# A change to a kernel

A Trainium2 kernel in raw Bass. Each change is traced through the code before it is run; then its result is given, and at the end why.

## The inputs

From the reference program:

~~~python
kernel_name = 'mk_conv_attn_hybrid_d2_conv_nchw768_r2_1fb899'
~~~

The reference program's inputs, by name, type and shape:

~~~text
x: float32 [8, 384, 32, 32]
L0_conv_conv_w: float32 [384, 412]
L0_conv_conv_b: float32 [384]
L1_attn_Wq: float32 [384, 384]
L1_attn_Wk: float32 [384, 384]
L1_attn_Wv: float32 [384, 384]
L1_attn_Wo: float32 [384, 384]
L1_attn_bo: float32 [384]
L1_ffn_in_weight: float32 [1536, 384]
L1_ffn_in_bias: float32 [1536]
L1_ffn_out_weight: float32 [1536, 384]
~~~

## The kernel

This version passes the check below. Parts that the changes do not touch are left out, as marked.

~~~python
from contextlib import ExitStack
import concourse.bass as bass
from concourse import mybir
F32 = mybir.dt.float32
F16 = mybir.dt.float16
ALU = mybir.AluOpType
ACT = mybir.ActivationFunctionType
AX_X = mybir.AxisListType.X
C = 384
NPIX = 1024
P = 128
KC = C // P
ROW = 32
BANK = 512
HALVES = NPIX // BANK
WSCALE = 256.0
PARTS = [(0, 0), (0, 1), (1, 0)]
def wait(eng, sem, value):
    if isinstance(value, int) and value <= 0:
        return
    eng.wait_ge(sem, value)
def wait_both(eng, first, second):
    ready = [(s, v if isinstance(v, int) else eng.to_reg(v)) for s, v in (first, second)]
# ... lines 24 to 32 left out
    def sem(self, name):
        return self.ctx.enter_context(self.nc.semaphore(f"{self.prefix}_{name}"))
def one_column(tile):
    return tile[:, :].rearrange("p (b c) -> p b c", c=ROW)[:, :, 0]
def over_columns(column):
    return column[:, :, None].broadcast_to([P, BANK // ROW, ROW])
# ... lines 39 to 54 left out
def conv_stage(nc, x_in, w_main, w_corr, group_mean, masks, selectors, corr_start, out, n_images):
    EPS = 1e-5
    NORM_EPS = 1e-12
    WINDOW = (PAD + 1) * ROW
    PADDED = NPIX + PAD * ROW
# ... lines 60 to 64 left out
    with ctx:
        N = Names(nc, ctx, "a")
# ... lines 67 to 71 left out
        mask = N.sb("mask", [P, KINDS + 1, ROW])
# ... lines 73 to 88 left out
        inv_col = N.sb("inv_col", [P, BANK // ROW])
# ... lines 90 to 102 left out
        shifted = [N.sem(f"shifted{p}") for p in range(2)]
# ... lines 104 to 129 left out
        def real(i):
            return not isinstance(i, int) or 0 <= i < n_images
# ... lines 132 to 141 left out
        def dmas(i, p, n=1):
            return 16 * n * ((i - p) // 2 + 1) if isinstance(i, int) else 8 * n * (i - p + 2)
        @block.sync
        def _(sp):
# ... lines 146 to 156 left out
            def step(s, p):
# ... lines 158 to 161 left out
                if real(s - 1):
                    wait_both(sp, (chi_ready, 2 * s), (clo_ready, s))
                    for n, (dr, dc) in enumerate(FORWARD):
                        d = dr * ROW + dc
                        sp.dma_start(cs[q][BACK + n:BACK + n + 2 * CB + 1:CB, d:NPIX],
                                     cs[q][n:n + 2 * CB + 1:CB, 0:NPIX - d]).then_inc(shifted[q], 16)
# ... lines 168 to 181 left out
        def _(pe):
# ... lines 183 to 189 left out
            def correlate(h):
                for r in range(h * BANK // ROW, (h + 1) * BANK // ROW):
                    n = 0
                    for a, b in PARTS:
                        for k in range(KC):
                            last = nc.tensor.matmul(
                                gram[:, r * ROW:(r + 1) * ROW],
                                fn[a][:, k, r * ROW:r * ROW + WINDOW],
                                fn[b][:, k, r * ROW:(r + 1) * ROW], start=n == 0, stop=n == 8)
# ... lines 199 to 214 left out
            def convolve(i, p):
                if isinstance(i, int) and i == 0:
# ... lines 217 to 219 left out
                pe.wait_ge(shifted[p], dmas(i, p, NF))
# ... lines 221 to 260 left out
        def _(dve):
# ... lines 262 to 267 left out
            def weights():
# ... lines 269 to 271 left out
                nc.vector.tensor_scalar(h, stage_w[:, :], WSCALE, None, ALU.mult).then_inc(set_up, 1)
                nc.vector.tensor_scalar(wc[0:NC + 1, :], stage_c[:, :], WSCALE, None, ALU.mult
                                        ).then_inc(set_up, 1)
                dve.wait_ge(set_up, 6)
                nc.vector.scalar_tensor_tensor(l, stage_w[:, :], WSCALE, h, ALU.mult,
                                               ALU.subtract).then_inc(set_up, 1)
                nc.vector.tensor_copy(wc[CB:CB + NC + 1, :], wc[0:NC + 1, :]).then_inc(set_up, 1)
                nc.vector.scalar_tensor_tensor(wc[2 * CB:2 * CB + NC + 1, :], stage_c[:, :], WSCALE,
                                               wc[0:NC + 1, :], ALU.mult, ALU.subtract
                                               ).then_inc(set_up, 1)
            def keep_shifts(i, h):
                dve.wait_ge(gram_ready, 2 * i + 1 + h)
                for kind in range(KINDS + 1):
                    last = nc.vector.tensor_tensor(
                        picked[:, kind, half(h)].rearrange("p (r c) -> p r c", c=ROW),
                        gram[:, half(h)].rearrange("p (r c) -> p r c", c=ROW),
                        mask[:, kind, None, :].broadcast_to([P, BANK // ROW, ROW]), ALU.mult)
# ... lines 289 to 300 left out
            def unit_features(i, p, n):
                if n < KC:
                    dve.wait_ge(clamped, INVERSE * (2 * i + 2))
                    nc.vector.tensor_tensor(sq[:, n, :], f[p][:, n, :], nrm[:, :], ALU.mult
# ... lines 305 to 311 left out
            def evict(i, p, n):
# ... lines 313 to 316 left out
                nc.vector.scalar_tensor_tensor(ob[p][:, j, half(h)], conv[n % 2][:, :], 1.0 / WSCALE,
                                               ob[p][:, j, half(h)], ALU.mult, ALU.add
# ... lines 319 to 328 left out
            def within_groups(i):
# ... lines 330 to 335 left out
                nc.vector.tensor_tensor(ev[:, :], dm[:, :], dm[:, :], ALU.mult).then_inc(spread, 1)
                dve.wait_ge(spread, 3 * i + 2)
                nc.vector.tensor_tensor(ev[:, :], ev[:, :], mv[:, :, 1], ALU.add).then_inc(spread, 1)
            def features(i, p):
# ... lines 340 to 343 left out
                for k in range(KC):
                    nc.vector.tensor_scalar(f[p][:, k, :], x[p][:, k, :], gm[:, k:k + 1],
                                            rs[:, k:k + 1], ALU.subtract, ALU.mult
                                            ).then_inc(f_ready, 1)
            def step(s, p):
# ... lines 349 to 360 left out
                if isinstance(s, int) and s == -1:
# ... lines 362 to 376 left out
        def _(act):
            def step(s, p):
                q = 1 - p
                if real(s + 1):
# ... lines 381 to 386 left out
                    for k in range(KC):
                        act.wait_ge(fn_ready, KC * (s + 1) + k + 1)
                        nc.scalar.activation(fn[0][:, k, 0:NPIX], sq[:, k, :], ACT.Copy
# ... lines 390 to 395 left out
                if real(s + 1):
                    wait(act, conv_ready, EV * s)
                    for k in range(KC):
                        nc.scalar.activation(fs[q][0][:, k, :], f[q][:, k, :], ACT.Copy
# ... lines 400 to 407 left out
                if real(s):
                    act.wait_ge(corr_ready, 2 * s + 2)
                    wait(act, conv_ready, EV * (s - 1))
                    nc.scalar.activation(cs[p][0:BACK, :], corr[0:BACK, :], ACT.Copy
                                         ).then_inc(chi_ready, 1)
                    act.wait_ge(chi_ready, 2 * s + 1)
                    nc.scalar.activation(cs[p][2 * CB:2 * CB + BACK, :], cs[p][0:BACK, :], ACT.Copy
# ... lines 415 to 425 left out
                    nc.gpsimd.tensor_tensor(sqs[:, :], sq[:, 0, :], sq[:, 1, :], ALU.add
                                            ).then_inc(folded, 1)
                    pool.wait_ge(folded, 2 * (s + 2) + 1)
                    pool.wait_ge(squared, KC * (s + 3))
                    nc.gpsimd.tensor_tensor(sqs[:, :], sqs[:, :], sq[:, 2, :], ALU.add
                                            ).then_inc(folded, 1)
                if real(s + 1):
                    for k in range(KC):
                        pool.wait_ge(fhi_ready, KC * (s + 1) + k + 1)
                        nc.gpsimd.tensor_tensor(fs[q][1][:, k, :], f[q][:, k, :], fs[q][0][:, k, :],
                                                ALU.subtract).then_inc(flo_ready, 1)
            steps(nc.gpsimd, step)
def conv_constants():
    import numpy as np
    group = C // 32
    of = np.arange(C) // group
    mean = (of[:, None] == of[None, :]).astype(np.float32) / np.float32(group)
    mean = mean.reshape(KC, P, KC, P).transpose(1, 0, 2, 3).reshape(P, KC * KC, P)
    masks = np.zeros((P, KINDS + 1, ROW), np.float32)
    sel = np.zeros((P, KINDS + 1, BACK), np.float32)
    for dr in range(PAD + 1):
        for q in range(ROW):
            for kind in range(KINDS):
                col = q - forward_column(kind, dr)
                if 0 <= col < ROW:
                    masks[dr * ROW + q, kind, col] = 1
                sel[dr * ROW + q, kind, FORWARD.index((dr, forward_column(kind, dr)))] = 1
            if dr == 0:
                masks[q, KINDS, q] = 1
                sel[q, KINDS, NF:BACK] = 1
    start = np.zeros((3 * CB, NPIX), np.float16)
    start[NC] = 1
    start[2 * CB + NC] = 1
    return {"group_mean": np.ascontiguousarray(mean), "masks": masks, "selectors": sel, "corr_start": start}
def corr_weight_rows():
    left = list(enumerate(REFERENCE_SHIFTS))
    rows = []
    for shift in CORR_ROWS:
        at = next(n for n, (_, s) in enumerate(left) if s == shift)
        rows.append(left.pop(at)[0])
    return rows
def attention_stage(nc, x_in, w_q, w_k, w_v, w_o, b_o, identity, out, n_images):
    HEAD = 32
    HG = P // HEAD
    GROUPS = KC
    IU = 24
    BLOCKS = IU // 2
    QUERIES = NPIX // 4
    WAVES = 2 * IU
    AHEAD = 8
    FILLS = 2 * HG
    NST = 2
    TILES = NPIX // P
    SCALE = HEAD ** -0.5
    EPS = 1e-5
    INVERSE = 3
    NORMED = 4
    NQKV = 6 * GROUPS
# ... lines 484 to 490 stand in the diff
        N = Names(nc, ctx, "b")
        ws = [[N.sb(f"w{n}{s}", [P, KC, C], F16) for s in range(2)] for n in "qkvo"]
        bo = N.sb("bo", [P, KC])
        mean_w = N.sb("mean_w", [P, P])
        ones = N.sb("ones", [P, HEAD])
        xl = N.sb("xl", [P, KC, NPIX])
        xs = [N.sb(f"xs{h}", [P, BANK]) for h in range(HALVES)]
        std = xs
        std_turned = N.sb("std_turned", [P, BANK])
        std_col = N.sb("std_col", [P, BANK // ROW])
        power = N.sb("power", [P, BANK // ROW])
        z = [N.sb(f"z{s}", [P, KC, NPIX], F16) for s in range(2)]
        staged = [[[N.sb(f"staged{e}{n}{s}", [P, NPIX], F16) for s in range(2)] for n in "qk"]
                  for e in range(2)]
        vstaged = N.sb("vstaged", [P, TILES, P])
        qst = [N.sb(f"qst{g}", [P, HG, NPIX], F16) for g in range(GROUPS)]
        kst = [N.sb(f"kst{g}", [P, HG, NPIX], F16) for g in range(GROUPS)]
        v = [N.sb(f"v{g}", [P, TILES, P]) for g in range(GROUPS)]
        mxp = [N.sb(f"mxp{e}", [P, 2, HG, HALVES]) for e in range(2)]
        top = N.sb("top", [P, ROW])
        top_turned = N.sb("top_turned", [P, ROW])
        shift = N.sb("shift", [2 * HG, P], F16)
        ex = [[[N.sb(f"ex{p}{e}{s}", [P, BANK]) for s in range(HG)] for e in range(2)]
              for p in range(2)]
        pair = [[N.sb(f"pair{p}{s}", [P, BANK]) for s in range(HG)] for p in range(2)]
        pvs = N.sb("pvs", [P, BANK])
        inv = N.sb("inv", [P, QUERIES])
        inv_col = N.sb("inv_col", [P, QUERIES // ROW])
        ao = [N.sb(f"ao{s}", [P, KC, NPIX], F16) for s in range(2)]
        ot = N.sb("ot", [P, BANK])
        xr = N.sb("xr", [P, KC, NPIX])
        room = [t[:, :, :].rearrange("p k n -> p (k n)") for t in (xr, ao[0], ao[1])]
        room = [room[0]] + [t.bitcast(F32) for t in room[1:]]
        stage_w = [room[0][:, 0:KC * C], room[0][:, KC * C:2 * KC * C], room[1][:, 0:KC * C],
                   room[2][:, 0:KC * C]]
        mx = N.ps("mx", [P, HG, BANK])
        st = [N.ps(f"st{e}", [P, BANK]) for e in range(NST)]
        pj = N.ps("pj", [P, BANK])
        pv = N.ps("pv", [P, BANK])
        w_loaded = [N.sem(f"w_loaded{n}") for n in "qkvo"]
        w_high = N.sem("w_high")
        w_low = N.sem("w_low")
        c_loaded = N.sem("c_loaded")
        const_set = N.sem("const_set")
        rows_set = N.sem("rows_set")
        power_set = N.sem("power_set")
        x_loaded = N.sem("x_loaded")
        x_folded = N.sem("x_folded")
        sq_folded = N.sem("sq_folded")
        mean_ready = N.sem("mean_ready")
        centred = N.sem("centred")
        squared = N.sem("squared")
        var_ready = N.sem("var_ready")
        inv_ready = N.sem("inv_ready")
        z_ready = N.sem("z_ready")
        zhi_ready = N.sem("zhi_ready")
        zlo_ready = N.sem("zlo_ready")
        proj_ready = N.sem("proj_ready")
        hi_staged = N.sem("hi_staged")
        lo_staged = N.sem("lo_staged")
        v_staged = N.sem("v_staged")
        stacked = [N.sem(f"stacked{g}") for g in range(GROUPS)]
# ... lines 553 to 558 stand in the diff
        pair_ready = N.sem("pair_ready")
        pv_ready = N.sem("pv_ready")
        sum_ready = N.sem("sum_ready")
        pv_moved = N.sem("pv_moved")
        sum_inverted = N.sem("sum_inverted")
        att_ready = N.sem("att_ready")
        ahi_ready = N.sem("ahi_ready")
        alo_ready = N.sem("alo_ready")
        o_ready = N.sem("o_ready")
        o_moved = N.sem("o_moved")
        o_added = N.sem("o_added")
        r_loaded = N.sem("r_loaded")
        stored = N.sem("stored")
        block = ctx.enter_context(nc.Block())
        def schedule(eng, prologue, unit, epilogue):
            last = n_images - 1
            prologue()
            for u in range(FIRST):
                unit(0, u, out_proj=False, norm=True)
            with eng.Fori(0, last - 1) as b:
                for u in range(FIRST, IU):
                    unit(b, u, load=True)
                for u in range(FIRST):
                    unit(b + 1, u)
            for u in range(FIRST, IU):
                unit(last - 1, u)
            for u in range(FIRST):
                unit(last, u, norm=False)
            for u in range(FIRST, IU):
                unit(last, u, norm=False, qkv=False)
            epilogue(last)
        def in_prologue(m):
            return isinstance(m, int) and m == 0
        def bank_of(m, i):
            return pv if in_prologue(m) and i % 2 else pj
        def stat_bank(m, h):
            return st[h] if isinstance(m, int) and m == 1 else bank_of(m, h)
        def square_scratch(m):
            return ot if in_prologue(m) else std_turned
        V_UNITS = [FIRST + 6 * g + 4 + part for g in range(GROUPS) for part in range(2)]
        VAR_AT = V_UNITS[2:4]
        MEAN_AT = ((V_UNITS[0], 1), (V_UNITS[1] + 2, 0))
        WHOLE = {V_UNITS[0]: 0, V_UNITS[1]: 1, V_UNITS[1] + 2: 1, VAR_AT[0]: 0, VAR_AT[1]: 0}
        CENTRE_FROM = (5, 1)
        def has_wave(b, h):
            return not (isinstance(b, int) and b == n_images - 1 and h + AHEAD >= WAVES)
        def before(b, u, lag):
            return (b, u - lag) if u >= lag else (b - 1, IU + u - lag)
        def lagging(b, u, lag):
            return not (isinstance(b, int) and b == 0 and u < lag)
        @block.sync
        def _(sp):
            def load_x(m):
                wait(sp, zlo_ready, 6 * m)
                sp.dma_start(xl[:, :, :], image_tile(x_in, m)).then_inc(x_loaded, 16)
            def load_r(b):
                wait(sp, stored, 16 * b)
                sp.dma_start(xr[:, :, :], image_tile(x_in, b)).then_inc(r_loaded, 16)
            def stack(m, g, piece):
                e = g % 2
                units_before = IU * (m - 1) + IU // GROUPS * (g + 1)
                if piece == PIECES:
                    wait_both(sp, (v_staged, 6 * m + 2 * g + 2), (pv_ready, 2 * units_before))
                    sp.dma_start(v[g][:, :, :], vstaged[:, :, :]).then_inc(stacked[g], 16)
                    return
                part = piece // 2
                if piece == 0:
                    wait_both(sp, (exp_ready, FILLS * units_before), (lo_staged, 12 * m + 4 * g + 2))
                else:
                    sp.wait_ge(lo_staged, 12 * m + 4 * g + 2 * part + 2)
                dst, parts = ((qst, (0, 1, 0)), (kst, (0, 0, 1)))[part]
                for h in range(piece % 2 * HG // 2, (piece % 2 + 1) * HG // 2):
                    low, high = [r for r in range(4) if r != h and r != (0 if h == HG - 1 else HG - 1)]
                    for r, s in zip((h, low, high), parts):
                        sp.dma_start(dst[g][r * HEAD:(r + 1) * HEAD, h, :],
# ... lines 634 to 640 stand in the diff
                    sp.dma_start(qst[g][3 * HEAD:3 * HEAD + 1, 0:HG - 1, q:q + P],
                                 shift[w * HG:w * HG + HG - 1, :]).then_inc(row_loaded[x % 2], 16)
                sp.dma_start(qst[g][0:1, HG - 1, q0:q0 + QUERIES], shift[HG - 1:2 * HG:HG, :]
                             ).then_inc(row_loaded[x % 2], 16)
            def prologue():
                load_x(0)
                for n, w in enumerate((w_q, w_k, w_v, w_o)):
                    sp.dma_start(stage_w[n].rearrange("p (k n) -> p k n", k=KC),
                                 w.rearrange("(k p) n -> p k n", p=P)).then_inc(w_loaded[n], 16)
                sp.dma_start(bo[:, :], b_o).then_inc(c_loaded, 16)
                load_x(1)
                for piece in range(PIECES + 1):
                    stack(0, 0, piece)
                for piece in range(PIECES + 1):
                    stack(0, 1, piece)
                sp.wait_ge(w_low, 4)
                load_r(0)
                sp.wait_ge(rows_set, 4 * GROUPS)
                load_rows(0, 0)
                for piece in range(PIECES + 1):
                    stack(0, 2, piece)
            def unit(b, u, qkv=True):
                if u <= PIECES and not in_prologue(b):
                    stack(b, 2, u)
                if 8 <= u <= 8 + PIECES and qkv:
                    stack(b + 1, 0, u - 8)
                if 16 <= u <= 16 + PIECES and qkv:
                    stack(b + 1, 1, u - 16)
                if u % 2 == 0 and has_wave(b, 2 * u - 1):
                    load_rows(*((b, u // 2 + 1) if u < IU - 2 else (b + 1, 0)))
            def epilogue(b):
                sp.wait_ge(o_added, 6 * (b + 1))
                sp.dma_start(image_tile(out, b), xr[:, :, :]).then_inc(stored, 16)
                sp.wait_ge(stored, 16 * (b + 1))
            last = n_images - 1
            prologue()
            for u in range(FIRST):
                unit(0, u)
            with sp.Fori(0, last - 1) as b:
                for u in range(FIRST, IU):
                    unit(b, u)
                    if u == FIRST:
                        load_x(b + 2)
                for u in range(FIRST):
                    unit(b + 1, u)
                sp.wait_ge(o_added, 6 * b + 6)
                sp.dma_start(image_tile(out, b), xr[:, :, :]).then_inc(stored, 16)
                load_r(b + 1)
            for u in range(FIRST, IU):
                unit(last - 1, u)
            for u in range(FIRST):
                unit(last, u)
            sp.wait_ge(o_added, 6 * last)
            sp.dma_start(image_tile(out, last - 1), xr[:, :, :]).then_inc(stored, 16)
            load_r(last)
            for u in range(FIRST, IU):
                unit(last, u, qkv=False)
            epilogue(last)
        @block.tensor
        def _(pe):
# ... lines 701 to 715 left out
            def project(m, i):
                g, kind, part = i // 6, (i % 6) // 2, i % 2
                if in_prologue(m) and i % 2 == 0 and g == 0:
# ... lines 719 to 747 left out
            def out_project(b, i):
                take(pj, o_moved, 6 * b + i + 1)
                done = BLOCKS * (b + 1) - (2 if i < KC else 0)
# ... lines 751 to 761 left out
            def scores(b, u, e, s):
                x, kh = u // 2, u % 2
                g, q0 = x // 4, x % 4 * QUERIES
                n = HG * e + s
                depth = P if s == HG - 1 else 3 * HEAD + 1
                if kh == 0 and n == 0:
                    pe.wait_ge(row_loaded[x % 2], ROWS * (BLOCKS // 2 * b + x // 2 + 1))
                wait(pe, exp_ready, FILLS * (IU * b + u) + n + 1 - NST)
# ... lines 770 to 776 left out
            def wave(b, h):
                number = WAVES * b + h + AHEAD
                x, w = (h + AHEAD) // 4, (h + AHEAD) % 4
                image, x = (b, x) if x < BLOCKS else (b + 1, x - BLOCKS)
# ... lines 781 to 784 left out
                for s in range(HG):
# ... lines 786 to 790 left out
            def weigh_values(b, u, e):
                x, kh = u // 2, u % 2
                unit_no = IU * b + u
                g = x // 4
                pe.wait_ge(exp_ready, FILLS * unit_no + HG * (e + 1))
                if kh == 0 and e == 0:
                    wait(pe, pv_moved, BLOCKS * b + x)
                    if x % 4 == 0:
                        pe.wait_ge(stacked[g], STACKED * (b + 1))
                for j in range(2):
                    kt = 4 * kh + 2 * e + j
                    for s in range(HG):
# ... lines 803 to 808 left out
            def weigh_sums(b, u, e):
                kh = u % 2
                pe.wait_ge(pair_ready, HG * (IU * b + u + 1))
                for s in range(HG):
# ... lines 813 to 835 left out
            def unit(b, u, out_proj=True, norm=True, qkv=True, load=False):
# ... lines 837 to 846 left out
                for e in range(2):
# ... lines 848 to 857 left out
                    if pieces[0][1]:
                        if pieces[0][0] == 0:
                            if u == FIRST:
                                pe.wait_ge(exp_ready, FILLS * (IU * b + u) + 1)
# ... lines 862 to 876 left out
                    if has_wave(b, 2 * u + e):
                        wave(b, 2 * u + e)
            def epilogue(b):
                for u, e in ((IU - 2, 1), (IU - 1, 0), (IU - 1, 1)):
                    weigh_values(b, u, e)
                    weigh_sums(b, u, e)
                for i in range(6):
                    out_project(b, i)
                    out_part(b, i, 0, 9)
            schedule(nc.tensor, prologue, unit, epilogue)
        @block.vector
        def _(dve):
            def centre(m, h, k):
                at = slice(h * BANK, (h + 1) * BANK)
                dve.wait_ge(mean_ready, 2 * m + h + 1)
                nc.vector.tensor_tensor(xl[:, k, at], xl[:, k, at], stat_bank(m, h)[:, :],
                                        ALU.subtract).then_inc(centred, 1)
            def invert_std(m, h, step):
                at = NORMED * (2 * m + h)
                if step == 0:
                    dve.wait_ge(var_ready, 2 * m + h + 1)
                    if not in_prologue(m):
                        dve.wait_ge(sq_folded, 4 * m + 4)
                    nc.vector.transpose(std_turned[:, :], stat_bank(m, h)[:, :]).then_inc(inv_ready, 1)
                    dve.wait_ge(inv_ready, at + 1)
                    nc.vector.tensor_scalar(std_col[:, :], one_column(std_turned), EPS, None, ALU.add
                                            ).then_inc(inv_ready, 1)
                if step == 2:
                    dve.wait_ge(inv_ready, at + 3)
                    nc.vector.transpose(std[h][:, :], over_columns(std_col)).then_inc(inv_ready, 1)
            def normalise(m, h, k):
                at = slice(h * BANK, (h + 1) * BANK)
                dve.wait_ge(inv_ready, NORMED * (2 * m + h + 1))
                dve.wait_ge(squared, 3 * (2 * m + h + 1))
                nc.vector.tensor_tensor(xl[:, k, at], xl[:, k, at], std[h][:, :], ALU.mult
                                        ).then_inc(z_ready, 1)
            def z_low(m, h, k):
                at = slice(h * BANK, (h + 1) * BANK)
                dve.wait_ge(zhi_ready, 6 * m + 3 * h + k + 1)
                nc.vector.tensor_tensor(z[1][:, k, at], xl[:, k, at], z[0][:, k, at],
                                        ALU.subtract).then_inc(zlo_ready, 1)
            def stage_low(m, i):
                g, kind, part = i // 6, (i % 6) // 2, i % 2
                if kind == 2:
                    return
                dve.wait_ge(hi_staged, 12 * m + 4 * g + 2 * kind + part + 1)
                hi, lo = staged[g % 2][kind]
                at = slice(part * BANK, (part + 1) * BANK)
                nc.vector.scalar_tensor_tensor(lo[:, at], bank_of(m, i)[:, :], 1.0 / WSCALE, hi[:, at],
                                               ALU.mult, ALU.subtract).then_inc(lo_staged, 1)
            def take_wave(b, h):
                number = WAVES * b + h + AHEAD
                x, w = (h + AHEAD) // 4, (h + AHEAD) % 4
                dve.wait_ge(mx_ready, number + 1)
                nc.vector.reduce_max(mxp[x % 2][:, w // 2, :, w % 2], mx[:, :, :], AX_X
                                     ).then_inc(mx_taken, 1)
                if w == 3:
                    block_no = BLOCKS * b + x
                    dve.wait_ge(mx_taken, number + 1)
                    nc.vector.reduce_max(top[:, 0:2 * HG],
# ... lines 937 to 951 stand in the diff
                    dve.wait_ge(pv_moved, BLOCKS * b + x + 1)
                    nc.vector.transpose(inv[:, :], pvs[:, QUERIES:BANK]).then_inc(sum_inverted, 1)
                if step == 1:
                    dve.wait_ge(sum_inverted, at + 1)
                    nc.vector.reciprocal(inv_col[:, :], inv[:, :].rearrange("p (b c) -> p b c", c=ROW)[:, :, 0]
                                         ).then_inc(sum_inverted, 1)
                if step == 2:
                    dve.wait_ge(sum_inverted, at + 2)
                    nc.vector.transpose(inv[:, :], inv_col[:, :, None].broadcast_to([P, QUERIES // ROW, ROW])
                                        ).then_inc(sum_inverted, 1)
            def attended(b, x):
                dve.wait_ge(sum_inverted, INVERSE * (BLOCKS * b + x + 1))
                nc.vector.tensor_tensor(pvs[:, 0:QUERIES], pvs[:, 0:QUERIES], inv[:, :], ALU.mult
                                        ).then_inc(att_ready, 1)
            NORMALISE = ((18, 6), (19, 1), (19, 2), (20, 6), (21, 1), (22, 5))
            def prologue():
                nc.vector.memset(top[:, :], 0.0).then_inc(const_set, 1)
                nc.vector.memset(mean_w[:, :], 1.0 / C)
                nc.vector.memset(ones[:, :], 1.0).then_inc(const_set, 1)
                def weight_low(n):
                    dve.wait_ge(w_high, n + 1)
                    h, l = (t[:, :, :].rearrange("p k n -> p (k n)") for t in ws[n])
                    nc.vector.scalar_tensor_tensor(l, stage_w[n], WSCALE, h, ALU.mult,
                                                   ALU.subtract).then_inc(w_low, 1)
                for h in range(HALVES):
                    for k in range(KC):
                        centre(0, h, k)
                weight_low(0)
                for step in range(INVERSE):
                    invert_std(0, 0, step)
                for k in range(KC):
                    normalise(0, 0, k)
                weight_low(1)
                for step in range(INVERSE):
                    invert_std(0, 1, step)
                for k in range(KC):
                    z_low(0, 0, k)
                for k in range(KC):
                    normalise(0, 1, k)
                weight_low(2)
                for k in range(KC):
                    z_low(0, 1, k)
                weight_low(3)
                for i in range(NQKV):
                    stage_low(0, i)
                    if i in (7, 8):
                        for k in range(KC):
                            centre(1, i - 7, k)
                    if i in (14, 15):
                        for step in range(INVERSE):
                            invert_std(1, i - 14, step)
                    if NQKV - AHEAD <= i < NQKV - 1:
                        take_wave(0, i - NQKV)
                for h in range(HALVES):
                    for k in range(KC):
                        normalise(1, h, k)
            def unit(b, u, out_proj=True, norm=True, qkv=True, load=False):
                def beside(n):
# ... lines 1010 to 1021 left out
                    if load and (u, n) in ((VAR_AT[1], 7), (VAR_AT[1] + 1, 5)):
                        invert_std(b + 2, 1, 2 * (u - VAR_AT[1]))
                    if load and (u, n) in NORMALISE:
                        normalise(b + 2, *divmod(NORMALISE.index((u, n)), KC))
                    if norm and u < 2 * KC and n == (1 if u % 2 else 5):
                        z_low(b + 1, u // KC, u % KC)
                for n in range(8):
                    if n % 4 == 0 and has_wave(b, 2 * u + n // 4 - 1):
                        take_wave(b, 2 * u + n // 4 - 1)
                    beside(n)
            def epilogue(b):
                attended(b, BLOCKS - 2)
                for step in range(INVERSE):
                    invert_sum(b, BLOCKS - 1, step)
                attended(b, BLOCKS - 1)
            schedule(nc.vector, prologue, unit, epilogue)
        @block.scalar
        def _(act):
            def square(m, h, k):
                act.wait_ge(centred, KC * (2 * m + h) + k + 1)
                wait(act, sq_folded, 4 * m + 2 * h + max(k - 1, 0))
                if k == 1 and not in_prologue(m):
                    act.wait_ge(inv_ready, 2 * NORMED * m)
                into = xs[h] if k == 0 else square_scratch(m)
                nc.scalar.activation(into[:, :], xl[:, k, h * BANK:(h + 1) * BANK], ACT.Square
                                     ).then_inc(squared, 1)
            def z_high(m, h, k):
                act.wait_ge(z_ready, 6 * m + 3 * h + k + 1)
                wait(act, proj_ready, NQKV * m)
                at = slice(h * BANK, (h + 1) * BANK)
                nc.scalar.activation(z[0][:, k, at], xl[:, k, at], ACT.Copy).then_inc(zhi_ready, 1)
            def stage_high(m, i):
                g, kind, part = i // 6, (i % 6) // 2, i % 2
                act.wait_ge(proj_ready, NQKV * m + i + 1)
                if i % 6 == 0:
                    if g == 2:
                        act.wait_ge(stacked[0], STACKED * (m + 1))
                    else:
                        wait(act, stacked[2 if g == 0 else 1], STACKED * m)
                if i % 6 == 4:
                    if g == 0:
                        wait(act, stacked[2], STACKED * m)
                    else:
                        act.wait_ge(stacked[g - 1], STACKED * (m + 1))
                if kind == 2:
                    nc.scalar.activation(vstaged[:, 4 * part:4 * part + 4, :],
                                         bank_of(m, i)[:, :].rearrange("p (t n) -> p t n", n=P), ACT.Copy,
                                         scale=1.0 / WSCALE).then_inc(v_staged, 1)
                else:
                    at = slice(part * BANK, (part + 1) * BANK)
                    nc.scalar.activation(staged[g % 2][kind][0][:, at], bank_of(m, i)[:, :], ACT.Copy,
                                         scale=1.0 / WSCALE).then_inc(hi_staged, 1)
            def exponential(b, u, e, s):
                unit_no = IU * b + u
                n = HG * e + s
                if lagging(b, u, 2):
                    act.wait_ge(pv_ready, 2 * (unit_no - 2) + e + 1)
                    act.wait_ge(pair_ready, HG * (unit_no - 2) + s + 1)
# ... lines 1080 to 1085 stand in the diff
                wait(act, alo_ready, block_no)
                wait(act, ahi_ready, block_no)
                nc.scalar.activation(pvs[:, :], pv[:, :], ACT.Copy).then_inc(pv_moved, 1)
            def attended_high(b, x):
                g, q0 = x % BLOCKS // 4, x % 4 * QUERIES
                act.wait_ge(att_ready, BLOCKS * b + x + 1)
                nc.scalar.activation(ao[0][:, g, q0:q0 + QUERIES], pvs[:, 0:QUERIES], ACT.Copy
                                     ).then_inc(ahi_ready, 1)
            def move_out(b, i):
                act.wait_ge(o_ready, 6 * b + i + 1)
                if i:
                    act.wait_ge(o_added, 6 * b + i)
                nc.scalar.activation(ot[:, :], pj[:, :], ACT.Identity, bias=bo[:, i % KC:i % KC + 1],
                                     scale=1.0 / WSCALE).then_inc(o_moved, 1)
            def prologue():
                act.wait_ge(c_loaded, 16)
                def weight_high(n):
                    act.wait_ge(w_loaded[n], 16)
                    nc.scalar.activation(ws[n][0][:, :, :].rearrange("p k n -> p (k n)"), stage_w[n],
                                         ACT.Copy, scale=WSCALE).then_inc(w_high, 1)
                for k in range(KC):
                    square(0, 0, k)
                weight_high(0)
                for k in range(KC):
                    square(0, 1, k)
                weight_high(1)
                for k in range(KC):
                    z_high(0, 0, k)
                weight_high(2)
                for k in range(KC):
                    z_high(0, 1, k)
                weight_high(3)
                for i in range(NQKV):
                    stage_high(0, i)
                    if i in (8, 10):
                        square(1, i // 2 - 4, 0)
# ... lines 1122 to 1127 stand in the diff
                        h, step = u // 2 - 6, u % 2
                        if n in (1, 5) and (step == 0 or n == 1):
                            square(b + 2, h, 2 * step + n // 5)
                    if norm and u in (0, 2, 4) and n in (1, 5):
                        z_high(b + 1, *divmod(u + n // 5, KC))
                    if qkv and u >= FIRST and n == {None: 6, 0: 3, 1: 7}[WHOLE.get(u)]:
# ... lines 1134 to 1139 stand in the diff
                        move_out(b - 1, u)
                for n in range(FILLS):
                    exponential(b, u, n // HG, n % HG)
                    beside(n)
            def epilogue(b):
                attended_high(b, BLOCKS - 2)
                move_pv(b, BLOCKS - 1)
                attended_high(b, BLOCKS - 1)
                for i in range(6):
                    move_out(b, i)
            schedule(nc.scalar, prologue, unit, epilogue)
        @block.gpsimd
        def _(pool):
            def attended_low(b, x):
                g, q0 = x % BLOCKS // 4, x % 4 * QUERIES
                pool.wait_ge(att_ready, BLOCKS * b + x + 1)
                pool.wait_ge(ahi_ready, BLOCKS * b + x + 1)
                nc.gpsimd.tensor_tensor(ao[1][:, g, q0:q0 + QUERIES], pvs[:, 0:QUERIES],
                                        ao[0][:, g, q0:q0 + QUERIES], ALU.subtract
                                        ).then_inc(alo_ready, 1)
            def add(b, i):
                h, j = i // KC, i % KC
                at = slice(h * BANK, (h + 1) * BANK)
                pool.wait_ge(o_moved, 6 * b + i + 1)
                if i == 0:
                    pool.wait_ge(r_loaded, 16 * (b + 1))
                nc.gpsimd.tensor_tensor(xr[:, j, at], xr[:, j, at], ot[:, :], ALU.add
                                        ).then_inc(o_added, 1)
            def fold_x(m, h):
                at = slice(h * BANK, (h + 1) * BANK)
                if h == 0:
                    pool.wait_ge(x_loaded, 16 * (m + 1))
                wait(pool, z_ready, 6 * (m - 1) + 3 * h + 3)
                nc.gpsimd.tensor_tensor(xs[h][:, :], xl[:, 0, at], xl[:, 1, at], ALU.add
                                        ).then_inc(x_folded, 1)
                pool.wait_ge(x_folded, 4 * m + 2 * h + 1)
                nc.gpsimd.tensor_tensor(xs[h][:, :], xs[h][:, :], xl[:, 2, at], ALU.add
                                        ).then_inc(x_folded, 1)
            def fold_square(m, h, k):
                pool.wait_ge(squared, 3 * (2 * m + h) + k + 1)
                wait(pool, sq_folded, 4 * m + 2 * h + k - 1)
                nc.gpsimd.tensor_tensor(xs[h][:, :], xs[h][:, :], square_scratch(m)[:, :], ALU.add
                                        ).then_inc(sq_folded, 1)
            def invert(m, h):
                pool.wait_ge(inv_ready, NORMED * (2 * m + h) + 2)
                nc.gpsimd.tensor_tensor(std_col[:, :], std_col[:, :], power[:, :], ALU.pow).then_inc(inv_ready, 1)
                pool.wait_ge(inv_ready, NORMED * (2 * m + h) + 3)
            def add_pair(b, u, s):
                unit_no = IU * b + u
                pool.wait_ge(exp_ready, FILLS * unit_no + HG + s + 1)
                if s == 0 and lagging(b, u, 2):
                    pool.wait_ge(sum_ready, 2 * (unit_no - 2) + 2)
                nc.gpsimd.tensor_tensor(pair[u % 2][s][:, :], ex[u % 2][0][s][:, :],
                                        ex[u % 2][1][s][:, :], ALU.add).then_inc(pair_ready, 1)
            def prologue():
                for h in range(HALVES):
                    fold_x(0, h)
# ... lines 1197 to 1203 left out
                for g in range(GROUPS):
                    nc.gpsimd.memset(kst[g][3 * HEAD:3 * HEAD + 1, 0:HG - 1, :], 1.0).then_inc(rows_set, 1)
                    nc.gpsimd.memset(qst[g][0:HEAD, HG - 1, :], 0.0).then_inc(rows_set, 1)
                    nc.gpsimd.memset(kst[g][0:HEAD, HG - 1, :], 0.0).then_inc(rows_set, 1)
                    pool.wait_ge(rows_set, 4 * g + 3)
                    nc.gpsimd.memset(kst[g][0:1, HG - 1, :], 1.0).then_inc(rows_set, 1)
# ... lines 1210 to 1217 left out
            def unit(b, u, out_proj=True, norm=True, qkv=True, load=False):
                for s in range(HG):
# ... lines 1220 to 1230 left out
            def epilogue(b):
                attended_low(b, BLOCKS - 2)
                attended_low(b, BLOCKS - 1)
# ... lines 1234 to 1236 left out
def ffn_stage(nc, x_in, w_in, b_in, w_out, out, n_images):
# ... lines 1238 to 1243 left out
    with ctx:
        N = Names(nc, ctx, "c")
# ... lines 1246 to 1258 left out
        std_col = N.sb("std_col", [P, BANK // ROW])
# ... lines 1260 to 1326 left out
        def _(pe):
# ... lines 1328 to 1337 left out
            def up(t, p, m):
                u = t * MC + m
                if m == 0:
                    pe.wait_ge(zlo_ready, t + 1)
                    if isinstance(t, int) and t == 0:
# ... lines 1343 to 1351 left out
            def down(t, m):
# ... lines 1353 to 1355 left out
                if isinstance(t, int) and t == 0 and m == 0:
# ... lines 1357 to 1384 left out
        def _(dve):
# ... lines 1386 to 1401 left out
            def normalise(t):
                dve.wait_ge(inv_ready, 3 * t + 3)
                dve.wait_ge(squared, t + 1)
                nc.vector.tensor_tensor(d[:, :, :], d[:, :, :],
                                        std[:, None, :].broadcast_to([P, KC, BANK]),
                                        ALU.mult).then_inc(z_ready, 1)
# ... lines 1408 to 1418 left out
            def evict(t, p):
                dve.wait_ge(out_used, (t + 1) * MC)
                if isinstance(t, int):
# ... lines 1422 to 1424 left out
                for j in range(KC):
                    nc.vector.scalar_tensor_tensor(ob[p][:, j, :], acc[j][:, :], 1.0 / WSCALE,
                                                   x[p][:, j, :], ALU.mult, ALU.add
# ... lines 1428 to 1444 left out
            for k in range(KC):
                dve.wait_ge(i_high, k + 1)
                nc.vector.scalar_tensor_tensor(wi[1][:, k, :], stage_i[:, k, :], WSCALE,
                                               wi[0][:, k, :], ALU.mult, ALU.subtract
# ... lines 1449 to 1454 left out
            nc.vector.scalar_tensor_tensor(wo[1][:, :, :], stage_o[:, :, :], WSCALE, wo[0][:, :, :],
                                           ALU.mult, ALU.subtract).then_inc(o_low, 1)
            tiles(nc.vector, body)
        @block.scalar
        def _(act):
# ... lines 1460 to 1468 left out
            def high(t, p):
                act.wait_ge(z_ready, t + 1)
                wait(act, hid_ready, (t - 1) * MC)
                nc.scalar.activation(z[p][0][:, :, :], d[:, :, :], ACT.Copy).then_inc(zhi_ready, 1)
            def gelu(t, m):
# ... lines 1474 to 1477 left out
                nc.scalar.activation(g[m % NG][:, :], hid[m % NH][:, :], ACT.Gelu,
                                     bias=bias[:, m:m + 1], scale=1.0 / WSCALE
                                     ).then_inc(gelu_ready, 1)
                act.wait_ge(gelu_ready, u + 1)
                nc.scalar.activation(gs[m % NS][0][:, :], g[m % NG][:, :], ACT.Copy
# ... lines 1483 to 1496 left out
            for k in range(KC):
                nc.scalar.activation(wi[0][:, k, :], stage_i[:, k, :], ACT.Copy, scale=WSCALE
# ... lines 1499 to 1503 left out
            nc.scalar.activation(wo[0][:, :, :], stage_o[:, :, :], ACT.Copy, scale=WSCALE
# ... lines 1505 to 1508 left out
        def _(pool):
# ... lines 1510 to 1515 left out
            def body(t, p, first, last):
# ... lines 1517 to 1519 left out
                pool.wait_ge(x_loaded[p], 16 * ((t - p) // 2 + 1) if isinstance(t, int)
# ... lines 1521 to 1572 left out
~~~

## The check

Each version is built for the chip and then run in the instruction-level simulator with its race detector on. The run must end, and the outputs must be finite and agree with the reference within bounds. A version can fail by a data race, a semaphore race, a deadlock, NaN or inf, wrong values, a read of memory that it has not written, or a refusal by the build. The simulator fills memory that was never written with NaN and refuses most reads of bytes that still belong to an earlier tile.

## Change 1, to the kernel above

~~~diff
--- before.py
+++ after.py
@@ -484,7 +484,8 @@
     FIRST = 6
     STACKED = 16 * (6 * HG + 1)
     ROWS = 16 * 3
-    TURN = 2 + P // ROW
+    TURN = 2
+    SHIFTED = P // ROW
     PIECES = 4
     ctx = ExitStack()
     with ctx:
@@ -553,6 +554,7 @@
         mx_ready = N.sem("mx_ready")
         mx_taken = N.sem("mx_taken")
         turned = N.sem("turned")
+        shift_ready = N.sem("shift_ready")
         row_loaded = [N.sem(f"row_loaded{e}") for e in range(2)]
         st_ready = N.sem("st_ready")
         exp_ready = N.sem("exp_ready")
@@ -634,7 +636,7 @@
                                      staged[e][part][s][h * HEAD:(h + 1) * HEAD, :]
                                      ).then_inc(stacked[g], 16)
             def load_rows(b, x):
-                sp.wait_ge(turned, TURN * (BLOCKS * b + x + 1))
+                sp.wait_ge(shift_ready, SHIFTED * (BLOCKS * b + x + 1))
                 g, q0 = x // 4, x % 4 * QUERIES
                 for w in range(2):
                     q = q0 + w * P
@@ -937,15 +939,8 @@
                                          mxp[x % 2][:, :, :, :].rearrange("p t h n -> p (t h) n"), AX_X
                                          ).then_inc(turned, 1)
                     dve.wait_ge(turned, TURN * block_no + 1)
+                    wait(dve, shift_ready, SHIFTED * block_no)
                     nc.vector.transpose(top_turned[:, :], top[:, :]).then_inc(turned, 1)
-                    dve.wait_ge(turned, TURN * block_no + 2)
-                    shifted = BLOCKS // 2 * b + (x - 1) // 2
-                    if not (isinstance(b, int) and b == 0 and x == 0):
-                        dve.wait_ge(row_loaded[(x - 1) % 2], ROWS * (shifted + 1))
-                    for a in range(P // ROW):
-                        nc.vector.tensor_scalar(shift[:, a * ROW:(a + 1) * ROW],
-                                                top_turned[a * ROW:a * ROW + 2 * HG, :], -1.0, None, ALU.mult
-                                                ).then_inc(turned, 1)
             def invert_sum(b, x, step):
                 at = INVERSE * (BLOCKS * b + x)
                 if step == 0:
@@ -1080,6 +1075,16 @@
                 act.wait_ge(st_ready, FILLS * unit_no + n + 1)
                 nc.scalar.activation(ex[u % 2][e][s][:, :], st[n % NST][:, :], ACT.Exp, scale=SCALE
                                      ).then_inc(exp_ready, 1)
+            def shift_rows(b, x):
+                block_no = BLOCKS * b + x
+                act.wait_ge(turned, TURN * block_no + 2)
+                shifted = BLOCKS // 2 * b + (x - 1) // 2
+                if not (in_prologue(b) and x == 0):
+                    act.wait_ge(row_loaded[(x - 1) % 2], ROWS * (shifted + 1))
+                for a in range(P // ROW):
+                    nc.scalar.activation(shift[:, a * ROW:(a + 1) * ROW],
+                                         top_turned[a * ROW:a * ROW + 2 * HG, :], ACT.Copy, scale=-1.0
+                                         ).then_inc(shift_ready, 1)
             def move_pv(b, x):
                 block_no = BLOCKS * b + x
                 act.wait_ge(sum_ready, 4 * block_no + 4)
@@ -1122,6 +1127,8 @@
                         square(1, i // 2 - 4, 1)
                     if i in (9, 11):
                         square(1, i // 2 - 4, 2)
+                    if i == 15:
+                        shift_rows(0, 0)
             def unit(b, u, out_proj=True, norm=True, qkv=True, load=False):
                 def beside(n):
                     if load and 12 <= u < 16:
@@ -1134,6 +1141,8 @@
                         stage_high(b + 1, u - FIRST)
                     if u % 2 and n == 3 and lagging(b, u, 3):
                         move_pv(b, (u - 3) // 2)
+                    if u % 2 == 0 and n == 4 and has_wave(b, 2 * u - 1):
+                        shift_rows(*((b, u // 2 + 1) if u < IU - 2 else (b + 1, 0)))
                     if u % 2 == 0 and n == 5 and lagging(b, u, 4):
                         attended_high(b, (u - 4) // 2)
                     if u < FIRST and out_proj and n == 7:
~~~

### Trace

1. Hunks in order.
 - Constants: `TURN` goes from 6 (`2 + P // ROW` = 2 + 4) to 2; new `SHIFTED = P // ROW` = 4.
 - Semaphores: new `shift_ready`.
 - SP `load_rows`: waits on `shift_ready` at 4 per block instead of `turned` at 6 per block.
 - DVE `take_wave`: the transpose into `top_turned` gains a wait on `shift_ready`. The wait on `turned` + 2, the `row_loaded` wait and the four writes of `shift` leave DVE.
 - ACT: new `shift_rows`, which reads `top_turned` and writes `shift`.
 - ACT prologue: `shift_rows(0, 0)` at i = 15.
 - ACT unit: `shift_rows` at even u, n = 4.

2. Do the block numbers agree across the three engines? In `take_wave(b, h)`, x = (h + 8) // 4, and the branch w == 3 needs h = -5, -1, 3, and so on.
 - The prologue calls it with h = i - 18. h = -5 falls at i = 13 and gives block 0, which pairs with `shift_rows(0, 0)` at i = 15 and SP's `load_rows(0, 0)`.
 - In a unit, h = 2u - 1 at even u, n = 0. u = 0 gives block 1, u = 10 gives block 6, and u = 22 gives x = 12, block 12b + 12.
 - ACT passes (b, u // 2 + 1), so 1 and 6, and (b + 1, 0) at u = 22, which is block 12(b + 1).
 - For the last image `has_wave` drops h + 8 >= 48. u = 20 (h = 39) remains and u = 22 (h = 43) goes, on all three engines. The counts agree.

3. Is `turned` counted correctly? Each block now gives one increment from the reduce and one from the transpose. Block 0 reaches 2 and block 1 reaches 4. DVE waits 2n + 1 after the reduce, and ACT waits 2n + 2, which only block n's transpose can complete. No printed line still expects the other four increments; the old `load_rows` wait moved to `shift_ready`.

4. Does ACT's `row_loaded` wait keep the old value when x is written as 0 of the next image? The old form with x = 12 gave 6b + 11 // 2 + 1 = 6b + 6 on `row_loaded[1]`. The new form with (b + 1, 0) gives 6(b + 1) + (-1) // 2 + 1 = 6b + 6 on `row_loaded[(-1) % 2]`, which is index 1. They are equal. The skip `in_prologue(b) and x == 0` applies only to the very first block, because u = 22 always passes at least image 1. For block 1, x = 1 gives index 0 at 48 × 1. Three DMAs of 16 make 48, so the whole previous load has read `shift` before ACT overwrites it.

5. Is `top_turned` protected in both directions? For read after write, `act.wait_ge(turned, TURN * block_no + 2)` precedes the four reads. For write after read, `wait(dve, shift_ready, SHIFTED * block_no)` makes the transpose of block 1 wait for 4, all four reads of block 0. Block 2 waits for 8. Block 0 waits for 0 and is skipped by `wait`, correctly, as nothing has read yet.

6. The removed `dve.wait_ge(turned, TURN * block_no + 2)` also kept the next `reduce_max(top...)` from overwriting `top` under the transpose. Is that lost? Before the next reduce into `top`, DVE executes `dve.wait_ge(mx_taken, number + 1)`, met by a DVE reduce that comes after the earlier transpose. The Trainium skill's PSUM page gives the VectorE queue as strict FIFO, and its VectorE page has the next op start after the pipeline has emptied. The later reduce's completion therefore comes after the transpose's reads, and the order stands.

7. `shift` for its reader: SP waits 4(n + 1) on `shift_ready` before the three DMAs of block n. All four increments come from ACT instructions, each attached to the writing activation, so 4(n + 1) means four finished pieces. Only ACT increments this semaphore, so no other increment can meet the wait.

8. Are the operands legal? The source `top_turned[a*32 : a*32 + 8]` starts at partition 0, 32, 64 or 96; the destination is `shift` at partition 0, columns 32a to 32a + 31, F16. Both are in SBUF and both are 8 × 32. The kernel already runs ACT copies from partition 0 to `2 * CB`, and ACT.Copy with a numeric scale, for example in `stage_high`. The ScalarE page gives func(scale × in + bias) in fp32, so the scale of -1.0 negates exactly and the F16 rounding on output is the same conversion as before. Copy is filler in every table set, so no wrong table arises.

9. Can the prologue deadlock? ACT at i = 15 waits for `turned` = 2. DVE produces that at i = 13, after `stage_low(0, 13)`, which needs `hi_staged` that ACT issued earlier, and after `mx_ready` of wave -5. The PE prologue lines are left out. DVE must pass that wave before `stage_low(0, 14)`, and project 16 reuses the prologue bank of project 14 (`bank_of` alternates), so PE reaches the wave before project 16. ACT's work through `stage_high(0, 15)` is already ahead of its new wait. SP's `load_rows(0, 0)` then sees 4, and it comes after `stack(0, 1, ...)`, which does not need this shift. Nothing in that chain waits on ACT beyond i = 15.

10. Can a steady unit deadlock? Take u = 10, block 6. ACT at n = 4 waits for block 6's transpose, the first DVE work of unit 10, and for block 5's rows.
 - Block 5's rows are already required by `scores(b, 10, 0, 0)` through `row_loaded`, and ACT has already consumed that score at `exponential(b, 10, 0, 0)`. That wait adds no dependence.
 - DVE's transpose waits for `shift_ready` of block 5, which ACT issued at u = 8, n = 4.
 - DVE's preceding work in unit 9 needs, in the printed lines, ACT results placed no later than unit 9, such as `zhi_ready` in early units. The hidden part of `beside` is not judged.
 - SP's rows of block 6 are first needed by PE at u = 12, two units on, and scores run only `NST` = 2 ahead of the exponentials.
 No cycle appears.

11. What of the seams? u = 22 in the loop feeds (b + 1, 0), needed at unit 0 of the next image. `last - 1` as an integer gives (last, 0). Symbolic b takes the same affine forms that DVE and SP already used. `shift` and `top_turned` keep their sizes, so no space changes.

12. Weighing: nothing found fails. The riskiest access is ACT reading `top_turned` while DVE goes on to the next block; `wait(dve, shift_ready, SHIFTED * block_no)` closes it, with the `row_loaded` wait closing `shift`. The remaining doubt is in the unprinted PE and DVE unit lines, where an ordering cycle could hide. The forecast is a pass.

Verdict before the run: it passes the check (chance of passing: 88 in 100).

### Result

The version passed the check. It also gave the right result on a Trainium2 chip.

## Why change 1 passed

A near version failed with a semaphore race:

~~~text
SemaphoreRace: DVE (I-11215) increments semaphore 165:b_turned from 6 to 7 and is not ordered after SP (I-3848)'s wait for it >= 6, which can be met by Activation (I-12449) (incremented it to 3), Activation (I-12450) (incremented it to 4), Activation (I-12451) (incremented it to 5), Activation (I-12452) (incremented it to 6) and also by Activation (I-12449) (incremented it to 3), Activation (I-12450) (incremented it to 4), Activation (I-12451) (incremented it to 5) and this update: on hardware the wait may pass after either.
~~~

From that version to this one:

~~~diff
--- before.py
+++ after.py
@@ -485,5 +485,6 @@
     STACKED = 16 * (6 * HG + 1)
     ROWS = 16 * 3
-    TURN = 2 + P // ROW
+    TURN = 2
+    SHIFTED = P // ROW
     PIECES = 4
     ctx = ExitStack()
@@ -554,4 +555,5 @@
         mx_taken = N.sem("mx_taken")
         turned = N.sem("turned")
+        shift_ready = N.sem("shift_ready")
         row_loaded = [N.sem(f"row_loaded{e}") for e in range(2)]
         st_ready = N.sem("st_ready")
@@ -635,5 +637,5 @@
                                      ).then_inc(stacked[g], 16)
             def load_rows(b, x):
-                sp.wait_ge(turned, TURN * (BLOCKS * b + x + 1))
+                sp.wait_ge(shift_ready, SHIFTED * (BLOCKS * b + x + 1))
                 g, q0 = x // 4, x % 4 * QUERIES
                 for w in range(2):
@@ -938,4 +940,5 @@
                                          ).then_inc(turned, 1)
                     dve.wait_ge(turned, TURN * block_no + 1)
+                    wait(dve, shift_ready, SHIFTED * block_no)
                     nc.vector.transpose(top_turned[:, :], top[:, :]).then_inc(turned, 1)
             def invert_sum(b, x, step):
@@ -1082,5 +1085,5 @@
                     nc.scalar.activation(shift[:, a * ROW:(a + 1) * ROW],
                                          top_turned[a * ROW:a * ROW + 2 * HG, :], ACT.Copy, scale=-1.0
-                                         ).then_inc(turned, 1)
+                                         ).then_inc(shift_ready, 1)
             def move_pv(b, x):
                 block_no = BLOCKS * b + x
~~~

The likeliest break is the wait of SP before it reads `shift`. Three facts of this version keep it right: the ACT pieces do `.then_inc(shift_ready, 1)`, no other printed line increments `shift_ready`, and SP waits `SHIFTED * (BLOCKS * b + x + 1)`. For block 0 the 4 can only be the four finished pieces.

In the near version those pieces incremented `turned`, which DVE also increments. SP waited for 6: two from DVE, four from ACT. The next block's first DVE increment did not wait for ACT. Per the message, DVE (I-11215) could supply the sixth count after I-12449, I-12450 and I-12451, so SP could pass with the piece of I-12452 unwritten. That I-11215 is the next block's `reduce_max` into `top` is likely, since the message gives only "from 6 to 7". In the kernel before the change all six increments came from DVE, in its queue order.

Splitting the counter also removed a guard. With `TURN` = 6 the wait for 7 before block 1's transpose needed all four ACT increments; with `TURN` = 2 the wait for 3 needs none. `wait(dve, shift_ready, SHIFTED * block_no)` restores that protection of `top_turned`. No run of a version without it is shown here. The deciding rule, one possible set of increments per wait, comes from the message.

The trace in hindsight. Step 7 decided it: "Only ACT increments this semaphore". Step 5 closed the other real risk, `top_turned`.

Step 6 is false in "has the next op start after the pipeline has emptied": the VectorE page adds that a next op that is not held starts earlier, and that the DRAIN is no visibility fence. The order of `top` rests on the step's other ground, the wait for `mx_taken`, raised by a later DVE instruction in a FIFO queue.

Steps 9 and 10 rest partly on left-out PE and DVE lines; the pass settles their deadlock doubt for the sizes run. The counts in steps 2 to 4 recompute: h = -5 at i = 13, 6b + 6, 48.

To carry over. When part of a counted sequence moves to another engine, check whether one semaphore now has two unordered incrementers, and which other waits relied on the old combined count.
